# A change to a kernel

A Trainium2 kernel in raw Bass. Each change is traced through the code before it is run; then its result is given, and at the end why.

## The inputs

The reference program's inputs, by name, type and shape:

~~~text
x: float32 [2048, 512]
adj: float32 [2048, 2048]
L0_gnn_adj_scaling_factor: float32 []
L0_gnn_weight: float32 [512, 512]
L0_gnn_wgt_alpha: float32 []
L0_gnn_act_alpha: float32 []
L0_gnn_act_alpha2: float32 []
L1_gnn_W1: float32 [512, 64]
L1_gnn_W2: float32 [64, 64]
L1_gnn_W3: float32 [512, 64]
L1_gnn_U1_0: float32 [512, 512]
L1_gnn_U1_1: float32 [512, 512]
L1_gnn_U2_0: float32 [512, 512]
L1_gnn_U2_1: float32 [512, 512]
L1_gnn_gamma: float32 [512]
L1_gnn_beta: float32 [512]
~~~

## The kernel

This version passes the check below. Parts that the changes do not touch are left out, as marked.

~~~python
import numpy as np
import concourse.bass as bass
from concourse import mybir
from contextlib import ExitStack
F32, F16, I32 = mybir.dt.float32, mybir.dt.float16, mybir.dt.int32
ALU, ACT, AX = mybir.AluOpType, mybir.ActivationFunctionType, mybir.AxisListType
P = 128
N, D, DA = 2048, 512, 64
T = N // P
KC = D // P
G = 4
NG = T // G
CH = 512
NC = N // CH
ROUND = 12582912.0
EPS = 1e-5
SX, SW, SA, SV = 2.0 ** 10, 2.0 ** 8, 2.0 ** 10, 2.0 ** 8
# ... lines 18 to 42 left out
RUN = 4
# ... lines 44 to 61 left out
class Chain:
    def __init__(self, eng, sem, base=0):
        self.eng, self.sem, self.base, self.n = eng, sem, base, 0
    def __call__(self, ins, behind=0):
        self.n += 1
        ins.then_inc(self.sem, 1)
        self.eng.wait_ge(self.sem, self.base + self.n - behind)
    def free(self, ins):
        self.n += 1
        ins.then_inc(self.sem, 1)
def build(nc, x, adjT, scal, w, W1T, W2, W3, U10, U11, U20, U21, gamma, beta, out):
    ctx = ExitStack()
    with ctx:
        def sb(name, shape, dt):
            return ctx.enter_context(nc.sbuf_tensor(name, shape, dt))
        def bank(name):
            return ctx.enter_context(nc.psum_tensor(name, [P, CH], F32))
        def sem(name):
            return ctx.enter_context(nc.semaphore(name))
# ... lines 81 to 89 left out
        XR = sb("XR", [P, T, 2, D], F16)
        VR = sb("VR", [P, T, 2, D], F16)
        x_all = XR[:, :, :, :].rearrange("p t h d -> p t (h d)").bitcast(F32)
        E = sb("E", [P, 2 * G, N], F32)
# ... lines 94 to 96 left out
        turns = sb("turns", [P, 2, 2, T, P], F16)
        AT, ET = turns[:, 0, :, :, :], turns[:, 1, :, :, :]
        EC = ET.rearrange("p h t c -> p (h t) c").rearrange("p (k h b) c -> p k h b c", k=NC, h=2)
        WS = sb("WS", [P, N], F32)
        UW = sb("UW", [P, KC, 2, D], F16)
        UV = sb("UV", [P, KC, 2, D], F16)
        AH = sb("AH", [P, T, P], F16)
        WPK = sb("WPK", [P, KC, 2, P], F16)
        order = sb("order", [P, N], F16)[:, :]
        XF = sb("XF", [P, D], F32)
        XHL = sb("XHL", [P, 2, D], F16)
        XT = sb("XT", [P, 2, KC, P], F16)
        PKf = sb("PKf", [P, P], F32)
        WF = sb("WF", [P, D], F32)
        UO = sb("UO", [P, D], F32)
        RT = sb("RT", [P, D], F32)
        VHL = sb("VHL", [P, 2, D], F16)
        AD = sb("AD", [P, D], F32)
        ident = sb("ident", [P, P], F16)
        ident32 = sb("ident32", [P, P], F32)
        minus = sb("minus", [P, P], F16)
        diag = sb("diag", [P, 2, 2, P], F16)
        id_sw = sb("id_sw", [P, P], F16)
        sc = sb("sc", [P, 32], F32)
# ... lines 121 to 126 stand in the diff
        ls = sb("ls", [P, 2 * G, NC], F32)
        lq = sb("lq", [P, 2 * G, 2], F32)
        tot = sb("tot", [P, 2 * G], F32)
        nmx = sb("nmx", [P, 2 * G], F32)
        g4 = sb("g4", [P, 27, G], F32)
        squares = sb("squares", [P, N // 2], mybir.dt.bfloat16)
        w8 = sb("w8", [P, G, WIN], F32)
        cand = sb("cand", [P, G, 8 * PARTS], F32)
        win = sb("win", [P, G, 1 + WIDE], F32)
        run = sb("run", [P, G, 1 + WIDE], F32)
        gate = sb("gate", [P, G, 1 + WIDE], F32)
        ge = sb("ge", [P, G, 1 + WIDE], F32)
        h8 = sb("h8", [P, G, WIN], F32)
        flag = sb("flag", [P, 32], F32)
        fq = sb("fq", [P, 4], F32)
        frs = rstd
        ZT = Khl[:, 0, 0:2 * D].bitcast(F32)
        BATCHES = NG - 1
        fin_y = [E[:, b, :] for b in range(NG - 1)]
        fin_x = [u[:, :, :, :].rearrange("p k h d -> p (k h d)").bitcast(F32) for u in (UW, UV)] + [E[:, NG - 1, :]]
        fin_y, fin_x = ([u.rearrange("p (t d) -> p t d", t=G) for u in us] for us in (fin_y, fin_x))
        end_x = XR[:, 0:G, :, :].rearrange("p t h d -> p t (h d)").bitcast(F32)
        mean_w = PKf
        bet, X1B = XHL[:, :, :].rearrange("p h d -> p (h d)").bitcast(F32), WF
# ... lines 151 to 153 left out
        sup = E[:, 0:2, :].rearrange("p a n -> p (a n)").bitcast(F16).rearrange("p (t d) -> p t d", t=T)
        U10p = E[:, 2, :].bitcast(F16).rearrange("p (k h d) -> p k h d", k=KC, h=2)
        U11p = E[:, 3, :].bitcast(F16).rearrange("p (k h d) -> p k h d", k=KC, h=2)
        raw = E[:, 4:6, :]
        misc = E[:, 6, :].rearrange("p (a d) -> p a d", a=4)
        X1T, tmp, own = misc[:, 0, :], misc[:, 1, :], misc[:, 2, 2 * P:3 * P]
        key_sums = misc[:, 2, 0:2 * P].rearrange("p (h c) -> p h c", h=2)
        to_round = VR[:, :, :, :].rearrange("p t h d -> p t (h d)").bitcast(F32)
        xq = [ET[:, h, :, :].rearrange("p t c -> p (t c)").rearrange("p (t d) -> p t d", t=G) for h in range(2)]
        wq = E[:, 7, 0:N // 2].bitcast(F16).rearrange("p (k d) -> p k d", k=KC)
        w1t = E[0:DA, 7, N // 2:N // 2 + D]
        w2s = E[0:DA, 7, N // 2 + D:N // 2 + D + DA]
        w3s = misc[:, 3, 0:KC * DA].rearrange("p (k d) -> p k d", k=KC)
        w_raw = ET[:, :, :, :].rearrange("p h t c -> p (h t c)").bitcast(F32).rearrange("p (k d) -> p k d", k=KC)
        u_raw = WS[:, :].rearrange("p (k d) -> p k d", k=KC)
        u_parts = (U10p, U11p, UW, UV)
        at_hi = (AT[:, 0, :, :], AH[:, :, :])
        LB = [bank("LB0"), bank("LB1")]
        TB = [bank("TB0"), bank("TB1")]
        LOGITS = LB + TB
        AB, RB, XB, UB = bank("AB"), bank("RB"), bank("XB"), bank("UB")
        (s_const, s_ident, s_scal, s_win, s_uin, s_wsmall, s_gb, s_vmean, s_wstat, s_wvar, s_lnvar, s_quantw, s_wscale,
         s_uscaled, s_upart_h, s_upart_l, s_lnpow, s_xq, s_xqT, s_xqTc, s_mm1, s_mm1r, s_sup, s_w12, s_wpk) = [sem(n) for n in (
            "s_const", "s_ident", "s_scal", "s_win", "s_uin", "s_wsmall", "s_gb", "s_vmean", "s_wstat", "s_wvar", "s_lnvar",
            "s_quantw", "s_wscale", "s_uscaled", "s_upart_h", "s_upart_l", "s_lnpow", "s_xq", "s_xqT", "s_xqTc",
# ... lines 179 to 185 stand in the diff
            "s_raw", "s_ah", "s_al", "s_mm2", "s_atout", "s_x1", "s_x1b", "s_x1out", "s_var", "s_pow")]
        s_xf, s_xh, s_xl, s_xout, s_xT, s_xTh, s_xTs, s_xTc, s_u, s_ue, s_uout, s_v, s_ve, s_vh, s_vl, s_vout, \
            s_pk, s_pkc, s_pklo = [sem(n) for n in (
                "s_xf", "s_xh", "s_xl", "s_xout", "s_xT", "s_xTh", "s_xTs", "s_xTc", "s_u", "s_ue", "s_uout",
                "s_v", "s_ve", "s_vh", "s_vl", "s_vout", "s_pk", "s_pkc", "s_pklo")]
        s_lf, s_lc, s_sq, s_max, s_exp, s_any, s_kept, s_rden = [
            sem(n) for n in ("s_lf", "s_lc", "s_sq", "s_max", "s_exp", "s_any", "s_kept", "s_rden")]
        s_a = sem("s_a")
        s_et = [sem(f"s_et{c}") for c in range(NC)]
        s_atinh = [sem(f"s_atinh{h}") for h in range(2)]
        s_atinl, s_rh, s_adin, s_r, s_re, s_rsum, s_rout, s_xr, s_vr = [sem(n) for n in (
            "s_atinl", "s_rh", "s_adin", "s_r", "s_re", "s_rsum", "s_rout", "s_xr", "s_vr")]
        s_w, s_wf, s_wh, s_wl = [sem(n) for n in ("s_w", "s_wf", "s_wh", "s_wl")]
        s_zin, s_y, s_yout, s_fvar, s_frs, s_res, s_out = [sem(n) for n in (
            "s_zin", "s_y", "s_yout", "s_fvar", "s_frs", "s_res", "s_out")]
        s_finx, s_finy = ([sem(f"{n}{b}") for b in range(NG - 1)] for n in ("s_finx", "s_finy"))
        s_endx, s_end = sem("s_endx"), sem("s_end")
        s_xin = [sem(f"s_xin{b}") for b in range(NG)]
        c_dve, c_act = sem("c_dve"), sem("c_act")
        opened = [s_a, s_lc, s_sq, s_mm1, s_mm1r, s_y, s_yout, s_pkc, s_pklo, s_re, s_rout,
                  s_wf, s_ue, s_uout, s_ve, s_vl, s_vout, s_x1out, s_xl, s_xT, s_xqT, s_xqTc]
        block = ctx.enter_context(nc.Block())
        def weights_src(u):
            return u.rearrange("(k p) d -> p k d", p=P)
# ... lines 210 to 233 left out
        def bank_of(s, g, c):
            return (AB, RB)[(first_use(s, g) + c) % 2]
# ... lines 236 to 238 left out
        def _(sp):
            sp.dma_start(w_raw, weights_src(w)).then_inc(s_win, 16)
            sp.dma_start(sc[:, 0:4], scal.partition_broadcast(P)).then_inc(s_scal, 16)
            for b in range(NG):
                sp.dma_start(x_all[:, G * b:G * b + G, :], x[G * P * b:G * P * (b + 1)].rearrange("(t p) d -> p t d", p=P)
# ... lines 244 to 247 left out
            def u_in(n):
                if n:
                    sp.wait_ge(s_upart_h, n)
                    sp.wait_ge(s_upart_l, n)
                sp.dma_start(u_raw, weights_src((U10, U11, U20, U21)[n])).then_inc(s_uin, 16)
            u_in(0)
            sp.dma_start(bet, beta.partition_broadcast(P)).then_inc(s_gb, 16)
            sp.dma_start(raw[:, 0, :], adjT[0]).then_inc(s_raw, 16)
            u_in(1)
# ... lines 257 to 263 left out
                sp.wait_ge(s_ue, t + 1 + OPEN)
                sp.dma_start(xu10_d[t], UO[:, :]).then_inc(s_uout, 16)
            def adj_in(t):
                sp.wait_ge(s_raw, 16 * t)
                sp.wait_ge(s_ah, t - 1)
                sp.wait_ge(s_diag, t - 1)
                sp.dma_start(raw[:, t % 2, :], adjT[t]).then_inc(s_raw, 16)
            def at_out(t, h):
                sp.wait_ge(s_ah, t + 1)
                sp.wait_ge(s_al, t + 1)
                if t:
                    sp.wait_ge(s_atout, 16 * t)
                sp.dma_start(adj_parts[t], turns[:, h, :, :, :].rearrange("p h t c -> p h (t c)")
                             ).then_inc(s_atout, 16)
            def diag_out(t):
                sp.wait_ge(s_diag, t + 1)
                if t:
                    sp.wait_ge(s_diagout, 16 * t + 16)
                sp.dma_start(adj_parts[t, :, :, t * P:(t + 1) * P], diag[:, t % 2, :, :]).then_inc(s_diagout, 16)
            def l0_tile(t, odd):
                l0_stores(t)
                at_out(t + 1, odd)
                adj_in(t + 3)
# ... lines 287 to 295 stand in the diff
            diag_out(0)
            u_in(3)
            for t in range(1, T - 3):
                l0_tile(t, (t + 1) % 2)
            for t in range(T - 3, T - 1):
                l0_stores(t)
                at_out(t + 1, (t + 1) % 2)
                diag_out(t)
                post0_stores(t - 1)
            sp.wait_ge(s_mm2, T - 1)
            sp.wait_ge(s_atout, 16 * T)
            sp.wait_ge(s_diagout, 16 * T)
            sp.dma_start(at_hi[0].rearrange("p t c -> p (t c)"), adj_parts[0, :, 0]).then_inc(s_atinh[0], 16)
            sp.dma_start(at_hi[1].rearrange("p t c -> p (t c)"), adj_parts[1, :, 0]).then_inc(s_atinh[1], 16)
            l0_stores(T - 1)
            post0_stores(T - 2)
            post0_stores(T - 1)
            diag_out(T - 1)
            def at_hi_in(rs, t, odd):
                sp.wait_ge(s_rh, t - 1 + rs * T)
                sp.dma_start(at_hi[odd].rearrange("p t c -> p (t c)"), adj_parts[t, :, 0]).then_inc(s_atinh[odd], 16)
            def at_lo_in(rs, t):
                sp.wait_ge(s_r, t + rs * T)
# ... lines 319 to 460 left out
        def _(pool):
# ... lines 462 to 467 left out
            q.memset(ident32[:, :], 0.0).then_inc(s_ident, 1)
            q.memset(minus[:, :], 0.0).then_inc(s_ident, 1)
            pool.wait_ge(s_ident, 4)
            for m, v in ((ident, 1.0), (id_sw, SW), (ident32, 1.0), (minus, -1.0)):
                q.affine_select(out=m[:, :], in_=m[:, :], compare_op=ALU.not_equal, fill=v, base=0,
                                pattern=[[-1, P]], channel_multiplier=1).then_inc(s_ident, 1)
            q.memset(mean_w[:, :], 1.0 / P).then_inc(s_const, 1)
            q.memset(powc[:, 0, :], -0.5).then_inc(s_const, 1)
            q.memset(powc[:, 1, :], 0.5).then_inc(s_const, 1)
            q.memset(Plz[:, :], 0.0).then_inc(s_const, 1)
            pool.wait_ge(s_const, 3)
            pool.wait_ge(s_wvar, 1)
            q.tensor_tensor(sc[:, 11:12], sc[:, 10:11], powc[:, 0, 0:1], ALU.pow).then_inc(s_wscale, 1)
            q.memset(order[:, 0:1], 1.0).then_inc(s_order, 1)
            for k in range(LOG_N):
                pool.wait_ge(s_order, k + 1)
                q.tensor_scalar(order[:, 2 ** k:2 ** (k + 1)], order[:, 0:2 ** k], 2.0 ** k, None,
                                ALU.add).then_inc(s_order, 1)
            def ln_root(b):
                tiles = slice(G * b, G * b + G)
                pool.wait_ge(s_lnvar, b + 1)
                q.tensor_tensor(rstd[:, tiles], rstd[:, tiles], powc[:, 0, tiles], ALU.pow).then_inc(s_lnpow, 1)
            def u_lo(n):
# ... lines 491 to 499 stand in the diff
                pool.wait_ge(s_xf, n + 1)
                pool.wait_ge(s_xh, n + 1)
                q.tensor_tensor(halves[:, 1, :], XF[:, :], halves[:, 0, :], ALU.subtract).then_inc(s_xl, 1)
            def pk_lo(n, s, t, before, count):
                i = bass.ts(t, P)
                pool.wait_ge(s_pkc, n + 1 + OPEN)
                pool.wait_ge(before, count + OPEN)
                q.tensor_tensor(Plz[0:DA, i], PKf[0:DA, :], Phh[0:DA, i], ALU.subtract).then_inc(s_pklo, 1)
                pool.wait_ge(s_pklo, 2 * n + 1 + OPEN)
                q.tensor_tensor(Khl[DA:P, s, i], PKf[DA:P, :], Khl[DA:P, s, i], ALU.subtract).then_inc(s_pklo, 1)
                pool.wait_ge(s_pklo, 2 * n + 2 + OPEN)
            def v_lo(m, halves=VHL):
                pool.wait_ge(s_vh, m + 1)
                q.tensor_tensor(halves[:, 1, :], RT[:, :], halves[:, 0, :], ALU.subtract).then_inc(s_vl, 1)
            def of(halves, t):
                return halves[:, bass.ds(t, 1), :, :].rearrange("p o h d -> p (o h) d")
            def l0(t):
                pool.wait_ge(s_var, t + 1)
                q.tensor_tensor(sc[:, 14:15], sc[:, 13:14], powc[:, 0, 0:1], ALU.pow).then_inc(s_pow, 1)
            def x1_beta(t):
                pool.wait_ge(s_x1, t + 1)
                pool.wait_ge(s_x1out, 16 * t + OPEN)
                q.tensor_tensor(X1B[:, :], X1T, bet, ALU.add).then_inc(s_x1b, 1)
# ... lines 523 to 532 left out
            u_lo(2)
            l0_tile(1)
            u_lo(3)
# ... lines 536 to 551 left out
            def post(t, last=False):
# ... lines 553 to 556 left out
                q.tensor_tensor(XHL[:, 1, :], WF[:, :], XHL[:, 0, :], ALU.subtract).then_inc(s_wl, 1)
# ... lines 558 to 591 left out
        def _(pe):
# ... lines 593 to 596 left out
            mm(LB[0][:, 0:2], mean_w[:, :], sc[:, 5:7], start=True, stop=True).then_inc(s_wstat, 1)
# ... lines 598 to 602 left out
            banks = (AB, RB)
            def xq_transposed(b, i):
                t = b * G + i
                pe.wait_ge(s_xq, b + 1)
                pe.wait_ge(s_xqTc, max(t - 1, 0) + OPEN)
                for k in range(KC):
                    ins = tr(TB[i % 2][:, :].bitcast(F16)[:, k * P:(k + 1) * P], xq[b % 2][:, i, k * P:(k + 1) * P], ident[:, :])
                ins.then_inc(s_xqT, 1)
            def xq_product(b, i):
                t = b * G + i
                pe.wait_ge(s_xqTc, t + 1 + OPEN)
                pe.wait_ge(s_mm1r, max(t - 1, 0) + OPEN)
# ... lines 615 to 623 left out
            def adj_product_hi(t, h):
                pe.wait_ge(s_ah, t + 1)
                pe.wait_ge(s_x1, t)
                for j in range(T):
                    mm(AB[:, :], turns[:, h, 0, j, :], sup[:, j, :], start=(j == 0), stop=False)
            def adj_product_lo(t, h, n=None):
                pe.wait_ge(s_al, t + 1)
                for j in range(T):
                    if j == T // 4 and n is not None:
                        x_halves_turned(n)
                    mm(AB[:, :], turns[:, h, 1, j, :], sup[:, j, :], start=False, stop=(j == T - 1))
# ... lines 635 to 671 left out
            def post0(n):
# ... lines 673 to 676 left out
                three(RB[:, :], xh, xl, lambda k: U11p[:, k, 0, :], lambda k: U11p[:, k, 1, :]).then_inc(s_v, 1)
                pe.wait_ge(s_wpk, 4)
                pk_product(n, XB)
            def post0_last(n):
# ... lines 681 to 685 left out
                three(RB[:, :], xh, xl, lambda k: U11p[:, k, 0, :], lambda k: U11p[:, k, 1, :]).then_inc(s_v, 1)
            pe.wait_ge(s_sup, NG)
# ... lines 688 to 707 left out
            def logits(s, g):
# ... lines 709 to 711 left out
                if g == 0:
# ... lines 713 to 715 left out
                    for t in range(G):
                        for c in range(NC):
# ... lines 718 to 721 left out
                            r_products(0, r, r % 2, (AB, RB)[r % 2], n, n + 2)
# ... lines 723 to 756 left out
            def r_one(rs, t):
# ... lines 758 to 760 left out
                r_products(rs, t, t % 2, (AB, RB)[t % 2], R_HI if woven else 0, R_ALL)
            def r_span(rs, a, b):
                with pe.Fori(a, b, 2) as t:
                    if a != T - R_LATE + 1:
                        pe.wait_ge(s_re, t - 1 + rs * T + OPEN)
                    r_products(rs, t, 1, RB, 0, R_ALL)
                    pe.wait_ge(s_re, t + rs * T + OPEN)
                    r_products(rs, t + 1, 0, AB, 0, R_ALL)
# ... lines 769 to 856 left out
                x_turned(n)
                x_rest(n)
                pe.wait_ge(s_ue, n + OPEN)
                pe.wait_ge(s_pkc, n + OPEN)
                pe.wait_ge(s_xTc, n + 1)
                pk_product(n, UB)
                w_product(T - 1)
                pe.wait_ge(s_pkc, n + 1 + OPEN)
                u_product(T - 1)
            step_order(0, logits, nothing, r_one, r_span, group_start, pairs, last_post)
            step_order(1, logits, nothing, r_one, r_span, group_start, pairs, last_post)
        @block.scalar
        def _(act):
            a = nc.scalar.activation
            def u_hi(n):
                act.wait_ge(s_uin, 16 * (n + 1))
                a(u_raw, u_raw, ACT.Copy, scale=SW).then_inc(s_uscaled, 1)
                act.wait_ge(s_uscaled, n + 1)
                a(u_parts[n][:, :, 0, :], u_raw, ACT.Copy).then_inc(s_upart_h, 1)
            def xq_copied(t):
                act.wait_ge(s_xqT, t + 1 + OPEN)
                act.wait_ge(s_mm1, max(t - 1, 0) + OPEN)
                a(XT[:, t % 2, :, :].rearrange("p k c -> p (k c)"),
# ... lines 880 to 895 stand in the diff
                for i in range(1, G):
                    xq_copied(G * b + i)
# ... lines 898 to 906 stand in the diff
            def x_hi(t):
                act.wait_ge(s_xf, t + 1)
                a(XR[:, bass.ds(t, 1), 0, :].rearrange("p o d -> p (o d)"), XF[:, :], ACT.Copy).then_inc(s_xh, 1)
            def xT_halves(n):
                act.wait_ge(s_xT, n + 1 + OPEN)
                a(XT[:, :, :, :].rearrange("p h k c -> p (h k c)"), XB[:, :].bitcast(F16), ACT.Copy).then_inc(s_xTc, 1)
            def xT_hi(n):
                act.wait_ge(s_xT, n + 1 + OPEN)
                a(XT[:, 0, :, :].rearrange("p k c -> p (k c)"), XB[:, :], ACT.Copy).then_inc(s_xTh, 1)
            def xT_lo(n):
                act.wait_ge(s_xTs, n - T + 1)
                a(XT[:, 1, :, :].rearrange("p k c -> p (k c)"), XB[:, :], ACT.Copy).then_inc(s_xTc, 1)
            def pk(n, s, t, bank):
                i, scale = bass.ts(t, P), SV / (SX * SW)
                act.wait_ge(s_pk, n + 1)
                act.wait_ge(s_pklo, 2 * n + OPEN)
                a(PKf[:, :], bank[:, 0:P], ACT.Copy, scale=scale).then_inc(c_act, 1)
                a(Phh[0:DA, i], bank[0:DA, 0:P], ACT.Copy, scale=scale).then_inc(c_act, 1)
                a(Phh[DA:P, i], bank[0:DA, 0:P], ACT.Copy, scale=scale).then_inc(c_act, 1)
                a(Khl[0:DA, s, i], bank[DA:P, 0:P], ACT.Copy, scale=scale).then_inc(c_act, 1)
                a(Khl[DA:P, s, i], bank[DA:P, 0:P], ACT.Copy, scale=scale).then_inc(s_pkc, 1)
            def v_hi(t):
                a(VR[:, bass.ds(t, 1), 0, :].rearrange("p o d -> p (o d)"), RT[:, :], ACT.Copy).then_inc(s_vh, 1)
            def post0(t, last=False):
                if last:
                    pk(t, 0, t, XB)
                act.wait_ge(s_u, t + 1)
                act.wait_ge(s_uout, 16 * t + OPEN)
                a(UO[:, :], UB[:, :], ACT.Copy, scale=SV / (SX * SW)).then_inc(s_ue, 1)
                if not last:
                    x_hi(t + 1)
                act.wait_ge(s_v, t + 1)
                act.wait_ge(s_vl, t + OPEN)
                a(RT[:, :], RB[:, :], ACT.Copy, scale=SV / (SX * SW)).then_inc(s_ve, 1)
                act.wait_ge(s_ve, t + 1 + OPEN)
                v_hi(t)
                if not last:
                    pk(t, 0, t, XB)
            def l0_tile(t):
                turn_free(t + 1)
                adj_hi(t + 1)
                xT_halves(t - 1)
# ... lines 949 to 954 stand in the diff
            u_hi(3)
            with act.Fori(2, T - 1) as t:
                l0_tile(t)
            xT_halves(T - 2)
            post0(T - 2)
            xT_halves(T - 1)
            post0(T - 1, True)
            def logits_out(qq, slot, chunks=range(NC)):
                for c in chunks:
                    act.wait_ge(s_lf, NC * qq + c + 1)
                    a(E[:, slot, c * CH:(c + 1) * CH], LOGITS[c][:, :], ACT.Copy, scale=1.0 / (SV * SV),
                      accum_out=ls[:, bass.ds(slot, 1), c:c + 1].rearrange("p a b -> p (a b)")).then_inc(s_lc, 1)
            def squared(qq, slot):
                act.wait_ge(s_lc, NC * qq + NC + OPEN)
                for h in range(2):
                    act.wait_ge(s_sq, (squares_done(qq - T - 1) if qq > T else 0) + h + OPEN)
                    a(squares[:, :], E[:, slot, h * N // 2:(h + 1) * N // 2], ACT.Square,
                      accum_out=lq[:, bass.ds(slot, 1), h]).then_inc(s_sq, 1)
            def slot_free(qq):
                for c in range(NC):
                    act.wait_ge(s_et[c], 16 * qq + 16)
            def logits(s, g):
                gq = s * NG + g
# ... lines 978 to 987 left out
            def terms(s, g, tiles=range(G)):
                gq = s * NG + g
                for t in tiles:
# ... lines 991 to 996 left out
                    a(E[:, slot, :], E[:, slot, :], ACT.Exp, bias=nmx[:, slot:slot + 1],
                      accum_out=tot[:, slot:slot + 1]).then_inc(s_exp, 1)
            def r_half(rs, t, late=False):
                r = t + rs * T
                act.wait_ge(s_rsum, r + 1)
                if late:
                    act.wait_ge(s_u, 2 * T)
                    a(XR[:, bass.ds(t, 1), 0, :].rearrange("p o d -> p (o d)"), RT[:, :], ACT.Copy).then_inc(s_vh, 1)
                else:
                    act.wait_ge(s_vout, 16 * t + OPEN)
                    a(VHL[:, 0, :], RT[:, :], ACT.Copy).then_inc(s_vh, 1)
            def r_out(rs, t, bank, late=False, half=True):
# ... lines 1009 to 1015 left out
                a(RT[:, :], bank[:, :], ACT.Copy, scale=rinv[:, bass.ds(t, 1)]).then_inc(s_re, 1)
                if rs == 0 and half:
                    r_half(rs, t, late)
            def r_one(rs, t):
                r_out(rs, t, (AB, RB)[t % 2], t >= T - R_LATE)
            def r_span(rs, a, b):
                late = rs == 0 and a >= T - R_LATE
                with act.Fori(a, b, 2) as t:
                    r_out(rs, t, RB, late)
                    r_out(rs, t + 1, AB, late)
            def post_out(t):
# ... lines 1027 to 1029 left out
                a(UO[:, :], UB[:, :], ACT.Copy, scale=SV / (SX * SW)).then_inc(s_ue, 1)
            def w_out(t):
                act.wait_ge(s_w, t + 1)
                act.wait_ge(s_wl, t)
                a(WF[:, :], XB[:, :], ACT.Copy, scale=SV / (SX * SW)).then_inc(s_wf, 1)
                act.wait_ge(s_wf, t + 1 + OPEN)
                act.wait_ge(s_xout, 16 * t)
                a(XHL[:, 0, :], WF[:, :], ACT.Copy).then_inc(s_wh, 1)
            def a_out(s, g, t, slot, bank):
                act.wait_ge(s_a, NC * (t + s * T + 1) + OPEN)
                act.wait_ge(s_rden, s * NG + g + 1)
                if s == 0:
                    act.wait_ge(s_xl, T + OPEN)
                    act.wait_ge(s_xT, t + T + OPEN)
                    a(XF[:, :], bank[:, :], ACT.Copy, scale=rden[:, slot:slot + 1]).then_inc(s_xf, 1)
                else:
# ... lines 1046 to 1050 left out
                    a(y[:, :], bank[:, :], ACT.Copy, scale=rden[:, slot:slot + 1]).then_inc(s_ue, 1)
# ... lines 1052 to 1098 left out
                post_out(T - 1)
            step_order(0, logits, terms, r_one, r_span, group_start, pairs, last_post)
            step_order(1, logits, terms, r_one, r_span, group_start, pairs, last_post)
        @block.vector
        def _(dve):
            v = nc.vector
            ch = Chain(dve, c_dve)
            dve.wait_ge(s_win, 16)
            for k in range(KC):
                i = v.bn_stats(st6[:, k, :], w_raw[:, k, :])
            ch(i)
            ch(v.bn_aggr(sc[:, 16:18], st6[:, :, :].rearrange("p a b -> p (a b)")))
            ch(v.tensor_tensor(sc[:, 6:7], sc[:, 16:17], sc[:, 16:17], ALU.mult))
            ch(v.tensor_tensor(sc[:, 6:7], sc[:, 6:7], sc[:, 17:18], ALU.add))
            dve.wait_ge(s_scal, 16)
            v.tensor_copy(sc[:, 5:6], sc[:, 16:17]).then_inc(s_vmean, 1)
            dve.wait_ge(s_wstat, 1)
            NW = D * D
            ch(v.tensor_copy(sc[:, 7:9], LB[0][:, 0:2]))
            ch(v.tensor_tensor(sc[:, 9:10], sc[:, 7:8], sc[:, 7:8], ALU.mult))
            ch(v.tensor_tensor(sc[:, 9:10], sc[:, 8:9], sc[:, 9:10], ALU.subtract))
            v.tensor_scalar(sc[:, 10:11], sc[:, 9:10], NW / (NW - 1.0), None, ALU.mult).then_inc(s_wvar, 1)
            ch(v.reciprocal(sc[:, 18:22], sc[:, 0:4]))
            ch(v.tensor_scalar(sc[:, 22:23], sc[:, 2:3], 1.0 / 15, None, ALU.mult))
# ... lines 1123 to 1133 stand in the diff
                    (ch if i == G - 1 else ch.free)(v.bn_stats(st6[:, i, :], x_all[:, G * b + i, :]))
                for i in range(G):
# ... lines 1136 to 1170 stand in the diff
                ct(v.tensor_scalar(AD[:, KC * DA:2 * KC * DA], w3s.rearrange("p k d -> p (k d)"), SW, None, ALU.mult))
                for wi in range(2):
                    src = AD[:, wi * KC * DA:(wi + 1) * KC * DA].rearrange("p (k c) -> p k c", k=KC)
                    c = slice(wi * DA, (wi + 1) * DA)
                    v.tensor_copy(WPK[:, :, 0, c], src).then_inc(s_wpk, 1)
                    dve.wait_ge(s_wpk, 2 * wi + 1)
                    v.tensor_tensor(WPK[:, :, 1, c], src, WPK[:, :, 0, c], ALU.subtract).then_inc(s_wpk, 1)
            def adj_sums(t):
                dve.wait_ge(s_raw, 16 * t + 16)
                v.tensor_reduce(key_sums[:, t % 2, :], raw[:, t % 2, :].rearrange("p (j c) -> p c j", j=T), AX.X,
                                ALU.add).then_inc(s_part, 1)
            def adj_lo(t):
                dve.wait_ge(s_ah, t + 1)
# ... lines 1184 to 1200 stand in the diff
                ct(v.tensor_tensor(own, raw[:, t % 2, bass.ts(t, P)], ident32[:, :], ALU.add))
                dve.wait_ge(s_diagout, 16 * t)
# ... lines 1203 to 1208 stand in the diff
                    adj_sums(t + 1)
                    adj_lo(t + 1)
                if not last and not first:
                    own_block(t + 1, ct)
                dve.wait_ge(s_mm2, t + 1)
                dve.wait_ge(s_x1b, t)
                ct(v.tensor_scalar(sc[:, 25:26], LB[0][:, 0:1], 2.0, 1.0, ALU.mult, ALU.add))
                ct(v.tensor_scalar(sc[:, 25:26], sc[:, 25:26], 1e-12, SA, ALU.max, ALU.mult))
                v.scalar_tensor_tensor(X1T, AB[:, :], sc[:, 24:25], x_all[:, t, :], ALU.mult, ALU.add).then_inc(s_x1, 1)
                dve.wait_ge(s_x1, t + 1)
                ct(v.bn_stats(st6[:, 0, :], X1T))
                ct.free(v.reciprocal(rinv[:, bass.ds(t, 1)], sc[:, 25:26]))
                ct(v.bn_aggr(mv[:, 0, :], st6[:, 0, :]))
                v.tensor_scalar(sc[:, 13:14], mv[:, 0, 1:2], EPS, None, ALU.add).then_inc(s_var, 1)
                dve.wait_ge(s_pow, t + 1)
                dve.wait_ge(s_xl, t + OPEN)
                ct(v.tensor_scalar(tmp, X1T, mv[:, 0, 0:1], sc[:, 14:15], ALU.subtract, ALU.mult))
                v.tensor_scalar(XF[:, :], tmp, 0.0, SX, ALU.max, ALU.mult).then_inc(s_xf, 1)
                assert ct.n == per0 - (3 if last or first else 1)
# ... lines 1228 to 1236 stand in the diff
            with dve.Fori(1, T - 1) as t:
                layer0(t)
                v.tensor_copy(sc[:, 26:27], sc[:, 25:26]).then_inc(c_dve, 1)
            dve.wait_ge(c_dve, base + per0 * (T - 1))
            layer0(T - 1, True)
            base -= 3
            base += per0 * T
            def row(k):
                return g4[:, k, :]
            junk = [WS[:, :].bitcast(mybir.dt.bfloat16)[:, h * N:(h + 1) * N] for h in range(2)]
            def s_of(e, t, k, op):
                return v.scalar_tensor_tensor(junk[t % 2], e, g4[:, k, t:t + 1], e, op, ALU.mult,
                                              accum_out=g4[:, F_, t:t + 1])
            def bisect(e, t):
                c = slice(t, t + 1)
                lo, hi, u, f, tgt, a1, a2 = (g4[:, k, c] for k in (LO, HI, U, F_, TGT, A1, A2))
                v.memset(lo, E_LOW)
                v.memset(hi, E_TOP)
                v.drain()
                with dve.Fori(0, BISECT):
                    v.tensor_tensor(u, lo, hi, ALU.add)
                    v.drain()
                    v.tensor_scalar(u, u, 0.5, None, ALU.mult)
# ... lines 1260 to 1272 left out
            def rank_equals(e, t):
# ... lines 1274 to 1277 left out
                v.tensor_tensor(rest, g4[:, TGT, t:t + 1], g4[:, F_, t:t + 1], ALU.subtract)
# ... lines 1279 to 1297 left out
                free = [cnt[1 - k][:, h * (N // RUN):(h + 1) * (N // RUN)].unsqueeze(1) for h in range(2)]
                v.tensor_copy(free[0], runs[:, :, RUN - 1].unsqueeze(1))
                v.drain()
                before = free[running(free, 0, N // RUN)][:, 0, :N // RUN - 1]
# ... lines 1302 to 1326 left out
            def first_guess(g, gq, ct):
                tiles, sl = slots_of(g)
                def moments():
# ... lines 1330 to 1337 left out
                    ct(v.scalar_tensor_tensor(row(VAR), row(MSQ), 1.0 / N, row(A1), ALU.mult, ALU.subtract))
# ... lines 1339 to 1347 left out
                ct.free(v.tensor_scalar(row(LNU).bitcast(I32), row(A1), -PER_E / 2, UNIT, ALU.mult, ALU.add))
# ... lines 1349 to 1351 left out
            def few_left(ct):
                ct.free(v.scalar_tensor_tensor(row(CAPU), row(U), FEW, row(TGT), ALU.mult, ALU.is_ge))
# ... lines 1354 to 1357 left out
            def by_width(ct, aim, last):
                per_sig = TOP_P / (2 * PHI_P)
                ct(v.tensor_tensor(row(D_), row(F_), row(TGT), ALU.subtract))
                ct.free(v.tensor_copy(g4[:, UP:DP + 1, :], g4[:, U:D_ + 1, :]))
# ... lines 1362 to 1364 left out
                ct.free(v.scalar_tensor_tensor(row(X_), row(A1), per_sig, row(RS), ALU.mult, ALU.mult))
                ct(v.scalar_tensor_tensor(row(LOW), row(A1), 0.0, row(A2), ALU.min, ALU.mult))
                ct.free(v.tensor_scalar(row(LOW), row(LOW), -BELOW_BEND * TOP_P, 1.0, ALU.mult, ALU.add))
                if ABOVE_BEND[s]:
                    ct(v.scalar_tensor_tensor(row(DU), row(A1), 0.0, row(A2), ALU.max, ALU.mult))
                    ct.free(v.scalar_tensor_tensor(row(LOW), row(DU), -ABOVE_BEND[s] * TOP_P, row(LOW), ALU.mult,
# ... lines 1371 to 1382 left out
            def by_slope(ct, aim):
                per_sig = TOP_P / (2 * PHI_P)
                ct.free(v.tensor_tensor(row(SU), row(U), row(UP), ALU.add))
                ct.free(v.tensor_tensor(row(DU), row(U), row(UP), ALU.subtract))
                ct.free(v.tensor_tensor(row(X_), row(U), row(RS), ALU.mult))
                few_left(ct)
                ct(v.tensor_tensor(row(D_), row(F_), row(TGT), ALU.subtract))
                ct.free(v.tensor_tensor(row(DD), row(D_), row(DP), ALU.subtract))
                ct.free(v.scalar_tensor_tensor(row(A1), row(U), aim, row(D_), ALU.mult, ALU.add))
                ct(v.reciprocal(row(SU), row(SU)))
                ct.free(v.scalar_tensor_tensor(row(DD), row(DD), -1.0, row(DD), ALU.mult, ALU.max))
                ct(v.tensor_tensor(row(DU), row(DU), row(SU), ALU.mult))
                ct.free(v.scalar_tensor_tensor(row(DD), row(U), INERTIA, row(DD), ALU.mult, ALU.add))
                ct(v.scalar_tensor_tensor(row(DU), row(DU), -1.0, row(DU), ALU.mult, ALU.max))
                ct.free(v.reciprocal(row(DD), row(DD)))
# ... lines 1398 to 1408 left out
            def search(g, gq, ct):
                tiles, sl = slots_of(g)
                if s == 0:
# ... lines 1412 to 1415 left out
                    ct.free(v.tensor_tensor(row(LNU), row(LNU), row(MEAN), ALU.subtract))
# ... lines 1417 to 1420 left out
                for it in range(SEARCH_N - 1):
                    for slot, t in tiles:
                        if it == 0:
                            dve.wait_ge(s_exp, G * gq + t + 1)
                            if t == G - 1:
                                ct(v.tensor_scalar(row(TGT), tot[:, sl], TOP_P, None, ALU.mult))
                                ct.free(v.reciprocal(row(A2), row(TGT)))
                                ct(v.tensor_scalar(row(DLO), tot[:, sl], 1.0 - TOP_P, None, ALU.mult))
                                ct.free(v.tensor_tensor(row(RS), row(A2), row(SIG), ALU.mult))
# ... lines 1430 to 1434 left out
                for slot, t in tiles:
# ... lines 1436 to 1443 left out
            def halved(slot, ct):
# ... lines 1445 to 1447 left out
                v.scalar_tensor_tensor(lo, kept, SE, hi, ALU.mult, ALU.subtract).then_inc(s_kept, 1)
# ... lines 1449 to 1459 left out
            def settle(g, gq, ct):
                tiles, sl = slots_of(g)
                wide = [P, G, WIDE]
                below = win[:, :, 1:]
                ct.free(v.tensor_tensor(win[:, :, 0], row(DLO), row(F_), ALU.subtract))
                ct.free(v.tensor_reduce(row(FULL), cand[:, :, 7:8 * PARTS:8], AX.X, ALU.max))
# ... lines 1466 to 1472 left out
                dve.wait_ge(c_dve, ct.base + ct.n)
# ... lines 1474 to 1477 left out
                ct.free(v.tensor_tensor(row(FULL), row(FULL), win[:, :, WIDE], ALU.max))
                ct(v.tensor_reduce(row(THR), run[:, :, 1:], AX.X, ALU.max))
                ct.free(v.tensor_tensor(run[:, :, 1:], below, row(THR).unsqueeze(2).broadcast_to(wide), ALU.is_equal))
                ct(v.tensor_tensor(row(FULL), row(FULL), row(THR), ALU.is_ge))
                ct(v.tensor_tensor(run[:, :, 1:], run[:, :, 1:], ge[:, :, 0:WIDE], ALU.mult))
                ct.free(v.tensor_tensor(row(FULL), row(FULL), ge[:, :, 0], ALU.max))
# ... lines 1484 to 1486 left out
                ct.free(v.tensor_scalar(row(BAD), row(BAD), 1.0, None, ALU.add))
# ... lines 1488 to 1491 left out
                for k in range(1, 4):
                    i = v.tensor_copy(fq[0:32, k:k + 1], fq[32 * k:32 * k + 32, 0:1])
                    (ct if k == 3 else ct.free)(i)
                ct(v.tensor_reduce(turned[0:32, 0:1], fq[0:32, :], AX.X, ALU.max))
                v.transpose(total[0:32, :], turned[0:32, :]).then_inc(s_any, 1)
                ct.free(masked(tiles[0][0], 0, THR))
                first_kept = ct.base + ct.n
# ... lines 1499 to 1509 left out
                with dve.If(any_flag != NEVER):
                    v.drain()
                    for slot, t in tiles:
                        repaired(slot, t)
                    masked(tiles[0][0], 0, THR)
                    v.drain()
                dve.wait_ge(c_dve, first_kept)
                for slot, t in tiles:
# ... lines 1518 to 1521 left out
                    if t == G // 2 - 1 and g < NG - 1 and early(g + 1) < G:
                        largest(g + 1, gq + 1, ct, slice(early(g + 1), G))
# ... lines 1524 to 1527 left out
            start = base
            for s in range(2):
                SEARCH_N = SEARCH[s]
                for g in range(NG):
                    ct = Chain(dve, c_dve, start)
                    gq = g + s * NG
                    if s and g == 0:
                        v.memset(lq[:, 2:G, 1], 0.0).then_inc(s_sqd, 1)
                        for t in range(2, G):
                            largest(g, gq, ct, slice(0 if t == 2 else t, t + 1))
# ... lines 1538 to 1541 left out
                    elif g == 0:
                        largest(g, gq, ct, slice(0, G))
                    first_guess(g, gq, ct)
                    search(g, gq, ct)
                    if g < NG - 1:
                        largest(g + 1, gq + 1, ct, slice(0, early(g + 1)))
                    settle(g, gq, ct)
                    start += ct.n
            ch = Chain(dve, c_dve, start)
            def normed(tiles, nth):
                n = len(tiles)
                first = tiles[0][0]
                for k, (m, y, x1) in enumerate(tiles):
                    (ch if k == n - 1 else ch.free)(v.bn_stats(st6[:, k, :], y))
                for k, (m, y, x1) in enumerate(tiles):
                    (ch if k == n - 1 else ch.free)(v.bn_aggr(mv[:, m, :], st6[:, k, :]))
                v.tensor_scalar(frs[:, first:first + n], mv[:, first:first + n, 1], EPS * SV * SV, None,
                                ALU.add).then_inc(s_fvar, 1)
                for k, (m, y, x1) in enumerate(tiles):
                    (ch if k == n - 1 else ch.free)(v.scalar_tensor_tensor(y, y, mv[:, m, 0:1], gam[:, :], ALU.subtract,
                                                                           ALU.mult))
                dve.wait_ge(s_frs, nth)
                for k, (m, y, x1) in enumerate(tiles):
# ... lines 1565 to 1602 left out
~~~

## The check

Each version is built for the chip and then run in the instruction-level simulator with its race detector on. The run must end, and the outputs must be finite and agree with the reference within bounds. A version can fail by a data race, a semaphore race, a deadlock, NaN or inf, wrong values, a read of memory that it has not written, or a refusal by the build. The simulator fills memory that was never written with NaN and refuses most reads of bytes that still belong to an earlier tile.

## Change 1, to the kernel above

~~~diff
--- before.py
+++ after.py
@@ -121,6 +121,7 @@
         mv = sb("mv", [P, T, 2], F32)
         st6 = sb("st6", [P, 4, 6], F32)
         rstd = sb("rstd", [P, T], F32)
+        ln_scale = sb("ln_scale", [P, 2, T], F32)
         powc = sb("powc", [P, 2, T], F32)
         rinv = sb("rinv", [P, T], F32)
         rden = sb("rden", [P, 2 * G], F32)
@@ -179,7 +180,7 @@
             "s_mm1", "s_mm1r", "s_sup", "s_w12", "s_wpk")]
         s_part = sem("s_part")
         s_sqd = sem("s_sqd")
-        s_lifted = sem("s_lifted")
+        s_lnscale, s_relu = sem("s_lnscale"), sem("s_relu")
         s_diag, s_diagout = sem("s_diag"), sem("s_diagout")
         s_order = sem("s_order")
         s_raw, s_ah, s_al, s_mm2, s_atout, s_x1, s_x1b, s_x1out, s_var, s_pow = [sem(n) for n in (
@@ -287,9 +288,9 @@
                 diag_out(t)
                 post0_stores(t - 1)
             adj_in(1)
-            u_in(2)
             at_out(0, 0)
             adj_in(2)
+            u_in(2)
             l0_stores(0)
             at_out(1, 1)
             adj_in(3)
@@ -491,9 +492,9 @@
                 pool.wait_ge(s_upart_h, n + 1)
                 q.tensor_tensor(u_parts[n][:, :, 1, :], u_raw, u_parts[n][:, :, 0, :],
                                 ALU.subtract).then_inc(s_upart_l, 1)
-            u_lo(0)
             for b in range(NG):
                 ln_root(b)
+            u_lo(0)
             pool.wait_ge(s_sup, NG)
             u_lo(1)
             def x_lo(n, halves):
@@ -880,16 +881,19 @@
                   TB[t % 2][:, :].bitcast(F16)[:, 0:D], ACT.Copy).then_inc(s_xqTc, 1)
             def support_out(t):
                 act.wait_ge(s_mm1, t + 1 + OPEN)
-                a(to_round[:, t, :], (AB, RB)[t % 2][:, :], ACT.Copy, scale=sc[:, 22:23]).then_inc(s_mm1r, 1)
-            def support_rounded(b):
-                tiles = slice(G * b, G * b + G)
-                act.wait_ge(s_lifted, b + 1)
-                a(sup[:, tiles, :], to_round[:, tiles, :], ACT.Copy, bias=-ROUND).then_inc(s_sup, 1)
+                a(to_round[:, t, :], (AB, RB)[t % 2][:, :], ACT.Relu, scale=sc[:, 27:28]).then_inc(s_mm1r, 1)
+            def relu(b):
+                act.wait_ge(s_lnscale, b + 1)
+                for t in range(G * b, G * b + G):
+                    a(to_round[:, t, :], x_all[:, t, :], ACT.Relu, scale=ln_scale[:, 0, t:t + 1],
+                      bias=ln_scale[:, 1, t:t + 1]).then_inc(s_relu, 1)
             def adj_hi(t):
                 act.wait_ge(s_raw, 16 * t + 16)
                 a(turns[:, t % 2, 0, :, :].rearrange("p t c -> p (t c)"), raw[:, t % 2, :], ACT.Copy,
                   scale=SA).then_inc(s_ah, 1)
-            u_hi(0)
+            relu(0)
+            relu(1)
+            relu(2)
             adj_hi(0)
             for b in range(NG):
                 xq_copied(G * b)
@@ -898,9 +902,8 @@
                     support_out(G * b + i - 1)
                 support_out(G * b + G - 1)
                 if b == 0:
-                    u_hi(1)
-                else:
-                    support_rounded(b - 1)
+                    relu(3)
+                    u_hi(0)
             def turn_free(t):
                 act.wait_ge(s_mm2, t - 1)
                 act.wait_ge(s_atout, 16 * t - 16)
@@ -949,6 +952,7 @@
                 post0(t - 1)
             act.wait_ge(s_mm1, T + OPEN)
             adj_hi(1)
+            u_hi(1)
             u_hi(2)
             x_hi(0)
             l0_tile(1)
@@ -1123,11 +1127,19 @@
             ch(v.tensor_scalar(sc[:, 23:24], sc[:, 1:2], 1.0 / 7, None, ALU.mult))
             ch(v.tensor_scalar(sc[:, 24:25], sc[:, 3:4], 1.0 / (15 * SA), sc[:, 0:1], ALU.mult, ALU.mult))
             ch(v.tensor_tensor(sc[:, 24:25], sc[:, 24:25], sc[:, 18:19], ALU.mult))
+            ch(v.tensor_tensor(sc[:, 27:28], sc[:, 22:23], sc[:, 23:24], ALU.mult))
+            ch(v.tensor_scalar(sc[:, 27:28], sc[:, 27:28], sc[:, 21:22], 15.0, ALU.mult, ALU.mult))
             dve.wait_ge(s_wscale, 1)
             ch(v.tensor_scalar(w_raw, w_raw, sc[:, 7:8], sc[:, 11:12], ALU.subtract, ALU.mult))
             ch(v.tensor_scalar(w_raw, w_raw, sc[:, 19:20], 1.0, ALU.mult, ALU.min))
             ch(v.tensor_scalar(w_raw, w_raw, -1.0, 7.0, ALU.max, ALU.mult))
             v.tensor_scalar(wq, w_raw, ROUND, ROUND, ALU.add, ALU.subtract).then_inc(s_quantw, 1)
+            def x_scale(b):
+                tiles = slice(G * b, G * b + G)
+                dve.wait_ge(s_lnpow, b + 1)
+                ch(v.tensor_scalar(ln_scale[:, 0, tiles], rstd[:, tiles], sc[:, 20:21], 15.0, ALU.mult, ALU.mult))
+                v.scalar_tensor_tensor(ln_scale[:, 1, tiles], mv[:, tiles, 0], -1.0, ln_scale[:, 0, tiles], ALU.mult,
+                                       ALU.mult).then_inc(s_lnscale, 1)
             for b in range(NG):
                 dve.wait_ge(s_xin[b], 16)
                 for i in range(G):
@@ -1136,35 +1148,27 @@
                     (ch if i == G - 1 else ch.free)(v.bn_aggr(mv[:, G * b + i, :], st6[:, i, :]))
                 tiles = slice(G * b, G * b + G)
                 v.tensor_scalar(rstd[:, tiles], mv[:, tiles, 1], EPS, None, ALU.add).then_inc(s_lnvar, 1)
+                if b:
+                    x_scale(b - 1)
+            x_scale(NG - 1)
             ch(v.memset(gate[:, :, :], 1.0))
             ch.free(v.memset(gate[:, :, 0], 0.0))
             ch(v.memset(flag[:, :], 0.0))
             def quantise_x(b):
-                tiles = slice(G * b, G * b + G)
-                dve.wait_ge(s_lnpow, b + 1)
-                for i in range(G):
-                    t = G * b + i
-                    (ch if i == G - 1 else ch.free)(v.tensor_scalar(
-                        to_round[:, t, :], x_all[:, t, :], mv[:, t, 0:1], rstd[:, t:t + 1], ALU.subtract, ALU.mult))
-                u = to_round[:, tiles, :]
-                ch(v.tensor_scalar(u, u, 0.0, sc[:, 20:21], ALU.max, ALU.mult))
-                ch(v.tensor_scalar(u, u, 1.0, 15.0, ALU.min, ALU.mult))
+                u = to_round[:, G * b:G * b + G, :]
+                dve.wait_ge(s_relu, G * b + G)
+                ch(v.tensor_scalar(u, u, 15.0, ROUND, ALU.min, ALU.add))
                 if b >= 2:
                     dve.wait_ge(s_xqT, G * (b - 1) + OPEN)
                 else:
                     dve.wait_ge(s_quantw, 1)
-                v.tensor_scalar(xq[b % 2], u, ROUND, ROUND, ALU.add, ALU.subtract).then_inc(s_xq, 1)
+                v.tensor_scalar(xq[b % 2], u, ROUND, None, ALU.subtract).then_inc(s_xq, 1)
             def quantise_support(b):
                 tiles = slice(G * b, G * b + G)
                 dve.wait_ge(s_mm1r, G * (b + 1) + OPEN)
                 u = to_round[:, tiles, :]
-                ch(v.tensor_scalar(u, u, sc[:, 23:24], 0.0, ALU.mult, ALU.max))
-                ch(v.tensor_scalar(u, u, sc[:, 21:22], 15.0, ALU.mult, ALU.mult))
-                if b < NG - 1:
-                    v.tensor_scalar(u, u, 15.0, ROUND, ALU.min, ALU.add).then_inc(s_lifted, 1)
-                else:
-                    ch(v.tensor_scalar(u, u, 15.0, ROUND, ALU.min, ALU.add))
-                    v.tensor_scalar(sup[:, tiles, :], u, ROUND, None, ALU.subtract).then_inc(s_sup, 1)
+                ch(v.tensor_scalar(u, u, 15.0, ROUND, ALU.min, ALU.add))
+                v.tensor_scalar(sup[:, tiles, :], u, ROUND, None, ALU.subtract).then_inc(s_sup, 1)
             def wpk_parts(ct):
                 dve.wait_ge(s_w12, 1)
                 ct(v.tensor_scalar(AD[:, 0:KC * DA], LB[1][:, 0:KC * DA], SW, None, ALU.mult))
@@ -1184,17 +1188,6 @@
                 v.scalar_tensor_tensor(turns[:, t % 2, 1, :, :].rearrange("p t c -> p (t c)"), raw[:, t % 2, :], SA,
                                        turns[:, t % 2, 0, :, :].rearrange("p t c -> p (t c)"), ALU.mult,
                                        ALU.subtract).then_inc(s_al, 1)
-            quantise_x(0)
-            quantise_x(1)
-            quantise_x(2)
-            quantise_support(0)
-            quantise_x(3)
-            quantise_support(1)
-            quantise_support(2)
-            quantise_support(3)
-            adj_lo(0)
-            adj_sums(0)
-            base = ch.n
             per0 = 9
             def own_block(t, ct):
                 dve.wait_ge(s_diag, t)
@@ -1203,6 +1196,19 @@
                 ct(v.tensor_scalar(diag[:, t % 2, 0, :], own, SA, None, ALU.mult))
                 v.scalar_tensor_tensor(diag[:, t % 2, 1, :], own, SA, diag[:, t % 2, 0, :], ALU.mult,
                                        ALU.subtract).then_inc(s_diag, 1)
+            quantise_x(0)
+            quantise_x(1)
+            quantise_x(2)
+            adj_lo(0)
+            adj_sums(0)
+            own_block(0, ch)
+            quantise_support(0)
+            quantise_x(3)
+            wpk_parts(ch)
+            quantise_support(1)
+            quantise_support(2)
+            quantise_support(3)
+            base = ch.n
             def layer0(t, last=False, first=False):
                 ct = Chain(dve, c_dve, t * per0 + base)
                 if not last:
@@ -1228,9 +1234,7 @@
             base = ch.n
             layer0(0, first=True)
             ct = Chain(dve, c_dve, base + per0 - 3)
-            own_block(0, ct)
             own_block(1, ct)
-            wpk_parts(ct)
             base += ct.n - 2
             v.tensor_copy(sc[:, 26:27], sc[:, 25:26]).then_inc(c_dve, 1)
             dve.wait_ge(c_dve, base + per0)
~~~

### Trace

1. Hunks in order.
- SBUF gains `ln_scale` [P,2,16] F32, 128 bytes per partition.
- Semaphore `s_lifted` goes; `s_lnscale` and `s_relu` arrive.
- SP: `u_in(2)` moves behind `at_out(0, 0)` and `adj_in(2)`.
- Pool: `u_lo(0)` moves behind the four `ln_root`.
- ACT: `support_out` becomes Relu with `sc[:, 27:28]`; `support_rounded` is replaced by `relu(b)`, which reads `x_all` and writes `to_round`. `u_hi(0)` follows batch 0 and `u_hi(1)` follows `adj_hi(1)`.
- DVE: two writes of `sc[:, 27:28]`; `x_scale`; shorter `quantise_x` and `quantise_support`; `own_block(0, ch)` moves before `quantise_support(0)` and `wpk_parts(ch)` before `quantise_support(1)`.

2. Arithmetic. Old support path: psum·sc22, ·sc23, max 0, ·sc21, ·15, min 15. New: sc27 = sc22·sc23, then ·sc21·15, and `ACT.Relu, scale=sc[:, 27:28]`. The Trainium skill (ScalarE: Activation LUTs) gives func(scale·in + bias), so relu of the product equals the old value for positive scales. Old x path: (x−mean)·rstd, max 0, ·sc20, min 1, ·15. New: A = rstd·sc20·15, B = −mean·A, relu(xA+B), min 15. Clamping at 15 after the multiply equals clamping at 1 before it. Only last-bit differences remain, which can flip an isolated rounding at a half step.

3. Does splitting the rounding change it? `ALU.min, ALU.add` with ROUND stores fp32 in `to_round`, in which values near 1.5·2^23 have spacing 1. The subtract then gives the integer, 0 to 15, exact in F16. The `ch` between the two orders them. Sound.

4. First use of the new names. For b=0 DVE increments `s_lnvar` to 1, Pool's `ln_root(0)` raises `s_lnpow` to 1, and in trip b=1 `x_scale(0)` waits for 1. It writes `ln_scale[:,0,0:4]` under `ch`, then row 1 with `s_lnscale`. `x_scale(3)` runs after the loop. ACT's `relu(b)` waits b+1, and the DVE chain already holds `s_xin[b]`, so `x_all` is loaded. `mv` was closed by `ch` on the last `bn_aggr`. Column 27 is inside the 32 of `sc`, is written before `s_quantw`, and reaches ACT through `s_mm1`. All bytes have writers.

5. `to_round` has four users. `relu(0)` raises `s_relu` to 4, and `quantise_x(0)` waits 4; batch 3 waits 16. `support_out(t)` rewrites tile t only after `s_mm1`, whose product follows `s_xq` from the DVE pass that last read it. `quantise_support(b)` waits `s_mm1r` at 4(b+1)+OPEN. No overlap there.

6. `xq` slots. xq[0] and xq[1] share ET with `w_raw`; batches 0 and 1 wait `s_quantw`. Batch 2 waits `s_xqT` 4+OPEN and batch 3 waits 8+OPEN. `adj_hi(1)` writes ET after `act.wait_ge(s_mm1, T + OPEN)`. The protections are intact.

7. Could ACT and DVE lock each other? ACT does relu 0–2, adj_hi(0), batch 0 copies and support tiles 0–3, relu(3), u_hi(0), then batches 1–3. DVE does xq 0, 1, then xq 2 (needs four transposes, made by PE and copied out by ACT in batch 0), adj_lo(0) (needs `s_ah` 1, issued before the loop), sums, own block, support 0 (tiles 0–3), then xq 3, which needs relu 16 and eight transposes. Batch 1 needs only `s_xq` 2, already given. Batch 3 products wait for `s_xq` 4, which nothing behind them feeds. It proceeds.

8. `wpk_parts(ch)` waits `s_w12` before supports 1–3, while PE and Pool wait for `s_sup` 4. If PE made w12 after that wait, this would stall. The producing lines are left out, with gaps both beside the statistics matmul and after `pe.wait_ge(s_sup, NG)`. Nothing printed shows the late position. The old copy was also read far later, so LB[1] is not shown as recycled. AD and WPK have no earlier user printed. This is a residual risk, not a finding.

9. U weights. `u_in(1)` waits `s_upart_h` 1 and `s_upart_l` 1. u_hi(0) needs only `s_uin` 16 and four support tiles; u_lo(0) follows the roots. `raw[0]` is requested before `u_in(1)`, so adj_hi(0) does not depend on it. The small-weight loads are not printed; if they stood behind `u_in(1)` and fed an early PE product, they would close a cycle. The printed lines do not place them there.

10. Next SP stretch: `adj_in(1)` gives `s_raw` 32, ACT runs adj_hi(1), u_hi(1), then u_hi(2), which needs `s_uin` 48. `at_out(0,0)` needs `s_ah` 1 and `s_al` 1; `adj_in(2)` needs `s_diag` 1, now provided by the early own block. `u_in(2)` needs both parts at 2: u_lo(1) follows `s_sup` 4. No part depends on ACT work behind u_hi(2).

11. `adj_in(2)` overwrites raw[0]. Readers: adj_hi(0) by `s_ah`, adj_lo(0) by `s_al` through `at_out(0,0)` ahead on SP, own block by `s_diag`. `adj_sums(0)` is earlier on DVE than the own block; the Trainium skill (TensorE: Matmul & The Clock Gate) calls VectorE strict FIFO, and the own block's `ct` finishes before its later `s_diag` instruction starts, so the earlier read is behind it.

12. Does own_block(1) wait for a store that is stuck? It needs `s_diagout` 16, while `diag_out(0)` stands after `adj_in(3)`, which needs `s_diag` 2. But `diag_out(1)` waits 16·1+16 after one store, and the end waits 16·T after T−1 stores, so the counter carries an unprinted 16 in advance. The wait is then met. Reuse of `own` is closed by `dve.wait_ge(s_diag, t)`.

13. ident32 is now read earlier. DVE has passed `s_wscale`, which Pool issues after the four selects, and `s_xqT`, from transposes using `ident`. PE's `s_ident` count is left out. FIFO order on Pool puts the select before the `s_wscale` instruction, and each Q7 core keeps its own partitions. Likely ordered.

14. Chain counts. `ch` now includes two increments of own_block(0) and two of wpk_parts before `base = ch.n`. layer0(0) adds 6, own_block(1) adds 2, the copy adds 1: 9 = per0, with `base += ct.n - 2` adding 0. A middle trip has 8+1 = 9. The assertion holds: 6 first, 8 middle, 6 last.

15. Legality: Relu with [P,1] scale and bias, PSUM source to SBUF; DVE operands are fp32 in SBUF, at most one stream plus pointers or two streams. `sup` gets F16 from DVE. Growth is 128 bytes; the total cannot be formed with sizes left out. `s_lifted` has no printed user left.

16. Weighing: no printed line yields a fault. The riskiest new access is SP's early overwrite of raw[0], closed by `sp.wait_ge(s_diag, t - 1)` together with `at_out(0, 0)`. Doubt remains over where w12 is made and over ident32. The forecast is that the version passes.

Verdict before the run: it passes the check (chance of passing: 80 in 100).

### Result

The version passed the check. It also gave the right result on a Trainium2 chip.

## Why change 1 passed

A near version deadlocked:

~~~text
DeadlockException: Deadlock detected!
simulate(): machine quiescent with 34 timeline(s) still parked — deadlock:
  core 0 I-1370: parked on SemWait { wait: SyncWait { sync_type: semaphore, id: 114, ant_name: Some("s_upart_h"), wait_mode: sem_ge_imm, wait_value: Some(1), wait_reg: None }, receive_overhead_ns: 35 }
  core 0 I-1917: parked on SemWait { wait: SyncWait { sync_type: semaphore, id: 117, ant_name: Some("s_xq"), wait_mode: sem_ge_imm, wait_value: Some(1), wait_reg: None }, receive_overhead_ns: 12 }
[cut]
~~~

From that version to this one:

~~~diff
--- before.py
+++ after.py
@@ -493,7 +493,7 @@
                 q.tensor_tensor(u_parts[n][:, :, 1, :], u_raw, u_parts[n][:, :, 0, :],
                                 ALU.subtract).then_inc(s_upart_l, 1)
-            u_lo(0)
             for b in range(NG):
                 ln_root(b)
+            u_lo(0)
             pool.wait_ge(s_sup, NG)
             u_lo(1)
~~~

The easiest break is Pool's issue order. In this version ACT runs `relu(0)`, `relu(1)`, `relu(2)`, batch 0 and `relu(3)` before `u_hi(0)`. Each `relu(b)` waits `act.wait_ge(s_lnscale, b + 1)`. DVE raises that in `x_scale(b)` after `dve.wait_ge(s_lnpow, b + 1)`, and Pool's `ln_root(b)` raises `s_lnpow`. So `u_hi(0)`, which gives `s_upart_h` 1, needs all four roots. Here the loop over `ln_root(b)` stands before `u_lo(0)`, so nothing a root needs depends on Pool's wait in `u_lo(0)`.

The near version has `u_lo(0)` first. Pool then waits for `s_upart_h` 1 and never reaches `ln_root(0)`. `s_lnpow` stays 0, `relu(0)` never starts, and `quantise_x(0)` never gives `s_xq` 1. The message fits both ends: I-1370 parked on `s_upart_h` >= 1, likely Pool's `u_lo(0)` (SP's `u_in(1)` waits for the same value), and I-1917 on `s_xq` >= 1, likely PE's `xq_transposed`. The links through ACT and DVE are in the cut part or read from the code. The old kernel could keep `u_lo(0)` first because ACT called `u_hi(0)` ahead of every batch, with no wait on a root. The deciding rule is from the code: a wait on an engine holds everything issued behind it, so a producer may not stand behind a wait that needs its own result.

The trace in hindsight. The forecast was right. Step 9 touched the deciding order with "u_lo(0) follows the roots", but gave it half a sentence and did not draw the cycle through `s_lnpow` and `s_lnscale`. Its "u_hi(0) needs only `s_uin` 16 and four support tiles" is false: `relu(0)` to `relu(3)` also stand ahead on ACT, so `s_lnscale` must reach 4 and all four roots must be done. Step 7 checked ACT against DVE and left Pool out; step 16 chose the early overwrite of `raw[0]` as the main risk. Step 15's "DVE operands are fp32 in SBUF" is too wide: the moved `wpk_parts` reads `LB[1]` in PSUM, and the moved `own_block` writes and reads `diag` in F16; both stood in the old kernel too. Steps 8, 12 and 13 rested on left-out lines. The pass settles for the checker that the `s_w12` wait is met, the advance on `s_diagout` suffices and `ident32` is ordered. The chip run gave the right result.

To carry over. When work moved on one engine comes to depend on a result from a second engine, list what that second engine waits for ahead of producing it, and follow each such wait back through the new order to see whether it returns to the moved work.
